# A change to a kernel

A Trainium2 kernel in raw Bass. Each change is traced through the code before it is run; then its result is given, and at the end why.

## The inputs

From the reference program:

~~~python
kernel_name = 'mk_decoder_postln_d1_seqx_r8_61fc00'
~~~

The reference program's inputs, by name, type and shape:

~~~text
x: float32 [4, 256, 256]
ctx_1024: float32 [4, 256, 128]
L0_attn_weight_qkv: float32 [3072, 256]
L0_attn_weight_proj: float32 [256, 2048]
L0_xattn_in_proj_w: float32 [256, 128]
L0_xattn_conv_w: float32 [256, 1, 4]
L0_xattn_conv_b: float32 [256]
L0_xattn_x_proj_w: float32 [40, 256]
L0_xattn_dt_proj_w: float32 [256, 8]
L0_xattn_dt_proj_b: float32 [256]
L0_xattn_A_log: float32 [256, 16]
L0_xattn_D: float32 [256]
L0_ffn_W_up: float32 [256, 256]
L0_ffn_W_down: float32 [256, 256]
L0_ffn_W_gate: float32 [8, 256]
L0_ffn_W_expert: float32 [256, 256]
~~~

## The kernel

This version passes the check below. Parts that the changes do not touch are left out, as marked.

~~~python
from contextlib import ExitStack
import concourse.bass as bass
from concourse import mybir
ALU = mybir.AluOpType
ACT = mybir.ActivationFunctionType
AX = mybir.AxisListType
F32 = mybir.dt.float32
F16 = mybir.dt.float16
BF16 = mybir.dt.bfloat16
I32 = mybir.dt.int32
P = 128
B, S, HID = 4, 256, 256
NH, NKV, D = 16, 4, 128
QPG = NH // NKV
GW = (QPG + 2) * D
NG = B * NKV
T = B * S
KT = HID // P
DM, NS, DC, DTR = 128, 16, 4, 8
DT = 256 // P
NE = 8
EPS = 1e-5
PE, ACTE, DVE, POOL = (mybir.EngineType.PE, mybir.EngineType.Activation, mybir.EngineType.DVE, mybir.EngineType.Pool)
LAG = 2
PE, ACTE, DVE, POOL = (mybir.EngineType.PE, mybir.EngineType.Activation, mybir.EngineType.DVE, mybir.EngineType.Pool)
PE, ACTE, DVE, POOL = (mybir.EngineType.PE, mybir.EngineType.Activation, mybir.EngineType.DVE, mybir.EngineType.Pool)
LAG = 2
W_SCALE = 64.0
QK_OUT = float(D) ** -0.25 / W_SCALE
V_OUT = 1.0 / 16.0
Y_OUT = 1.0 / 256.0
MASKED = -3.0e38
SMALL = 0.01
def batch_group(i):
    return (i // NKV, i % NKV) if isinstance(i, int) else ((i >> 2) & 3, i & 3)
def batch_group(i):
    return (i // NKV, i % NKV) if isinstance(i, int) else ((i >> 2) & 3, i & 3)
def decoder_kernel(nc, xT, x, wqkvT, wpT, ctxT, inT, conv_w, conv_b, xprojT, dtT, dt_b, A_log, D_skip,
                   upT, downT, gateT, expert, out):
    bc_rows = nc.dram_tensor("bc_rows", (2 * NS, T), F32, kind="Internal").ap()
    with ExitStack() as ctx:
        def sb(name, shape, dt=F32):
            return ctx.enter_context(nc.sbuf_tensor(name, shape, dt))
        def sem(name):
            return ctx.enter_context(nc.semaphore(name))
        xT_f = sb("xT_f", [P, KT, T])
        xT_hi = sb("xT_hi", [P, KT, T], F16)
        xT_lo = sb("xT_lo", [P, KT, T], F16)
        wqkv_f = sb("wqkv_f", [P, KT, NKV * GW])
        wqkv_hi = sb("wqkv_hi", [P, KT, NKV * GW], F16)
        wqkv_lo = sb("wqkv_lo", [P, KT, NKV * GW], F16)
        wp_f = sb("wp_f", [P, NH, HID])
        wp_hi = sb("wp_hi", [P, NH, HID], F16)
        wp_lo = sb("wp_lo", [P, NH, HID], F16)
        resid = sb("resid", [P, B * KT, HID])
        q_hi = sb("q_hi", [P, QPG * S], F16)
# ... lines 57 to 66 left out
        rsum = sb("rsum", [P, QPG, 2])
        ident = sb("ident", [P, P])
        ident_b = sb("ident_b", [P, P], BF16)
        mask_f = sb("mask_f", [P, P])
        mask_b = sb("mask_b", [P, P], BF16)
        in_w = sb("in_w", [P, 2 * P])
        cw = sb("cw", [P, DT, DC])
        cb = sb("cb", [P, DT])
        xp_w = sb("xp_w", [P, DT, DTR + 2 * NS])
        dt_w = sb("dt_w", [DTR, 2 * P])
        dtb = sb("dtb", [P, DT])
        a_mat = sb("a_mat", [P, DT, NS])
        d_col = sb("d_col", [P, DT])
        u = sb("u", [P, DT, T])
        dt = sb("dt", [P, DT, T])
        du = sb("du", [P, DT, T])
        y_acc = sb("y_acc", [P, DT, T])
        decay = sb("decay", [P, DT, T])
        drive = sb("drive", [P, DT, T])
        h_st = sb("h_st", [P, DT, B * (S + DC - 1)])
        b_row = sb("b_row", [P, T])
        c_row = sb("c_row", [P, T])
        xdbl = sb("xdbl", [DTR + 2 * NS, T])
        up_w = sb("up_w", [P, KT, HID])
        down_w = sb("down_w", [P, KT, HID])
        gate_w = sb("gate_w", [P, KT, NE])
        exp_w = sb("exp_w", [P, KT, HID])
        stats = sb("stats", [P, 2 * B, 6])
        mv = sb("mv", [P, 2 * B, 2])
        veps = sb("veps", [P, 2 * B])
        rstd = sb("rstd", [P, 2 * B])
        mhalf = sb("mhalf", [P, 2 * B])
        top = sb("top", [P, 2 * B, 8])
        top_d = sb("top_d", [P, 2 * B, 2])
        top_e = sb("top_e", [P, 2 * B, 2])
        top_s = sb("top_s", [P, 2 * B, 1])
        top_r = sb("top_r", [P, 2 * B, 1])
        rw = sb("rw", [P, 2 * B, 2])
        rw_sum = sb("rw_sum", [P, 2 * B, 1])
        ctx_sb = du[:, 0, :]
        x_pad = h_st[:].rearrange("p j (b l) -> p j b l", b=B)
        wq_flat = wqkv_f[:].rearrange("p k n -> p (k n)")
        z_silu = wq_flat[:, 0:2048].rearrange("p (t n) -> p t n", n=HID)
# ... lines 110 to 115 left out
        bank = [ctx.enter_context(nc.psum_tensor(f"bank{n}", [P, 512], F32)) for n in range(8)]
# ... lines 117 to 122 left out
        ctx_loaded, cw_loaded, scanw_loaded, late_loaded = sem("ctx_loaded"), sem("cw_loaded"), sem("scanw_loaded"), sem("late_loaded")
        bc_stored, b_loaded, c_loaded, out_stored = sem("bc_stored"), sem("b_loaded"), sem("c_loaded"), sem("out_stored")
        pad_zeroed, consts, consts_b = sem("pad_zeroed"), sem("consts"), sem("consts_b")
        x_hi_done, x_lo_done, x_rest_lo = sem("x_hi_done"), sem("x_lo_done"), sem("x_rest_lo")
# ... lines 127 to 138 left out
        proj_done, proj_added = sem("proj_done"), sem("proj_added")
        decay_ready, drive_ready, scan_done, hc_ready, acc_done = (sem("decay_ready"), sem("drive_ready"), sem("scan_done"),
                                                                   sem("hc_ready"), sem("acc_done"))
        st_done, mv_done, veps_done, rstd_done = sem("st_done"), sem("mv_done"), sem("veps_done"), sem("rstd_done")
        x1_ready, z_ready, gated_ready, gT_ready, res2_ready = (sem("x1_ready"), sem("z_ready"), sem("gated_ready"),
# ... lines 144 to 148 left out
        block = ctx.enter_context(nc.Block())
        def loop(engine, start, end):
            return nc.Fori(start, end, engines=[engine], hint_back_edge=True)
        @block.sync
        def _(sp):
# ... lines 154 to 158 left out
            sp.dma_start(in_w[:], inT).then_inc(ctx_loaded, 16)
            sp.dma_start(cw[:], conv_w.rearrange("(j p) k -> p j k", p=P)).then_inc(cw_loaded, 16)
            sp.dma_start(wqkv_f[:, :, GW:], wq_v[:, :, GW:]).then_inc(wq_loaded, 16)
            sp.dma_start(xp_w[:], xprojT.rearrange("(j p) n -> p j n", p=P)).then_inc(scanw_loaded, 16)
            sp.dma_start(dt_w[:], dtT).then_inc(scanw_loaded, 16)
            sp.dma_start(a_mat[:], A_log.rearrange("(j p) n -> p j n", p=P)).then_inc(scanw_loaded, 16)
            with nc.allow_non_contiguous_dma(reason="three short columns"):
                sp.dma_start(cb[:], conv_b.rearrange("(j p) -> p j", p=P)).then_inc(scanw_loaded, 16)
                sp.dma_start(dtb[:], dt_b.rearrange("(j p) -> p j", p=P)).then_inc(scanw_loaded, 16)
                sp.dma_start(d_col[:], D_skip.rearrange("(j p) -> p j", p=P)).then_inc(scanw_loaded, 16)
            sp.dma_start(wp_f[:], wpT.rearrange("(h p) n -> p h n", p=P)).then_inc(wp_loaded, 16)
            sp.dma_start(xT_f[:, :, S:], xT_v[:, :, S:]).then_inc(x_rest_loaded, 16)
            sp.dma_start(resid[:], x.rearrange("(t p) n -> p t n", p=P)).then_inc(late_loaded, 16)
            sp.dma_start(up_w[:], upT.rearrange("(k p) n -> p k n", p=P)).then_inc(late_loaded, 16)
            sp.dma_start(down_w[:], downT.rearrange("(k p) n -> p k n", p=P)).then_inc(late_loaded, 16)
            sp.dma_start(gate_w[:], gateT.rearrange("(k p) n -> p k n", p=P)).then_inc(late_loaded, 16)
            sp.dma_start(exp_w[:], expert.rearrange("(k p) n -> p k n", p=P)).then_inc(late_loaded, 16)
            sp.wait_ge(xdbl_done, 2)
            sp.dma_start(bc_rows, xdbl[DTR:, :]).then_inc(bc_stored, 16)
            sp.wait_ge(bc_stored, 16)
            sp.dma_start(b_row[:], bc_rows[0:1, :].broadcast_to((P, T))).then_inc(b_loaded, 16)
            sp.dma_start(c_row[:], bc_rows[NS:NS + 1, :].broadcast_to((P, T))).then_inc(c_loaded, 16)
            with sp.Fori(1, NS) as n:
                sp.wait_ge(drive_ready, 2 * n)
                sp.dma_start(b_row[:], bc_rows[bass.ds(n, 1), :].broadcast_to((P, T))).then_inc(b_loaded, 16)
                sp.wait_ge(hc_ready, 2 * n)
                sp.dma_start(c_row[:], bc_rows[bass.ds(n + NS, 1), :].broadcast_to((P, T))).then_inc(c_loaded, 16)
            out_v = out.rearrange("b (a p) n -> b p a n", p=P)
            for b in range(B):
                sp.wait_ge(y_ready, 2 * b + 2)
                sp.dma_start(out_v[b], res3[:, 2 * b:2 * b + 2, :]).then_inc(out_stored, 16)
            sp.wait_ge(out_stored, 16 * B)
        @block.tensor
        def _(pe):
            def products(o, lhs, rhs, start=True, stop=True, skip=False):
                n = len(lhs)
                for k in range(n):
                    (lh, ll), (rh, rl) = lhs[k], rhs[k]
                    pe.matmul(o, lh, rh, start=start and k == 0, stop=False, skip_group_check=skip)
                    pe.matmul(o, lh, rl, start=False, stop=False, skip_group_check=skip)
                    m = pe.matmul(o, ll, rh, start=False, stop=stop and k == n - 1, skip_group_check=skip)
                return m
            def wq(g, off):
                return [(wqkv_hi[:, k, bass.ds(g * GW + off, D)], wqkv_lo[:, k, bass.ds(g * GW + off, D)]) for k in range(KT)]
            def xt(at, n):
                return [(xT_hi[:, k, bass.ds(at, n)], xT_lo[:, k, bass.ds(at, n)]) for k in range(KT)]
            def q_unit(i, pair):
                b, g = batch_group(i)
                for n in range(2):
                    m = products(ps_qkv[:, n * S:(n + 1) * S], wq(g, (2 * pair + n) * D), xt(b * S, S))
                m.then_inc(qk_ready, 1)
            def k_unit(i):
                b, g = batch_group(i)
                products(ps_qkv[:, 0:S], wq(g, QPG * D), xt(b * S, S)).then_inc(qk_ready, 1)
            def v_unit(i):
                b, g = batch_group(i)
                for t in range(2):
                    m = products(ps_qkv[:, t * D:(t + 1) * D], xt(b * S + t * P, P), wq(g, (QPG + 1) * D))
                m.then_inc(v_ready, 1)
            def scores(i):
                pe.matmul(ps_s0, ident_b[:], mask_b[:].unsqueeze(1).broadcast_to((P, QPG, P)),
                          start=True, stop=False, skip_group_check=True)
                for h in range(QPG):
# ... lines 222 to 224 left out
                for pair in range(2):
                    o = ps_s1[pair]
                    pe.matmul(o[:, :, P:S], ident_b[:], mask_b[:].unsqueeze(1).broadcast_to((P, 2, P)),
                              start=True, stop=False, skip_group_check=True)
                    for n in range(2):
# ... lines 230 to 233 left out
            def transposes(i, h):
                k = 4 * i + h
                pe.wait_ge(probs_ready, k + 1)
                if not (isinstance(k, int) and k < 2):
                    pe.wait_ge(pt_out, k - 1)
                o = ps_pt[h % 2]
                pe.transpose(o[:, 0:P], e_sb[:, h, 0:P], ident[:])
                pe.transpose(o[:, P:2 * P], e_sb[:, h, P:2 * P], ident[:])
                pe.transpose(o[:, 2 * P:3 * P], e_sb[:, h, 2 * P:3 * P], ident[:]).then_inc(pt_ready, 1)
            def pv(i, h):
                k = 4 * i + h
                pe.wait_ge(pt_out, k + 1)
                if h % 2 == 0 and not (isinstance(k, int) and k == 0):
                    pe.wait_ge(o_lo_done, 2 * i + h // 2)
                o = ps_o[:, (h % 2) * S:(h % 2 + 1) * S]
                p_t = pt_sb[:, h % 2, :]
                pe.matmul(o, v_sb[:, 0, :], p_t[:, 0:S], start=True, stop=False, skip_group_check=True)
                pe.matmul(o[:, P:S], v_sb[:, 1, :], p_t[:, S:S + P], start=False, stop=True,
                          skip_group_check=True).then_inc(pv_done, 1)
            def project(i, pair):
                g = batch_group(i)[1]
                pe.wait_ge(o_lo_done, 2 * i + pair + 1)
                if pair == 0 and not (isinstance(i, int) and i == 0):
                    pe.wait_ge(proj_added, i)
                for n in range(2):
                    h = 2 * pair + n
                    w = [t[:, bass.ds(g * QPG + h, 1), :].rearrange("p a n -> p (a n)") for t in (wp_hi, wp_lo)]
                    for a in range(2):
                        m = products(ps_proj[:, a * HID:(a + 1) * HID],
                                     [(o_hi[:, h, a * P:(a + 1) * P], o_lo[:, h, a * P:(a + 1) * P])], [w],
                                     start=(h == 0 and a == 0), stop=(h == QPG - 1), skip=True)
                m.then_inc(proj_done, 1)
            def x_proj(c):
                for j in range(DT):
                    m = pe.matmul(ps_qkv[0:DTR + 2 * NS, :], xp_w[:, j, :], u[:, j, c * 512:(c + 1) * 512],
                                  start=j == 0, stop=j == DT - 1)
                m.then_inc(xp_done, 1)
            def dt_proj(j, c):
                pe.matmul(ps_qkv[:], dt_w[:, j * P:(j + 1) * P], xdbl[0:DTR, c * 512:(c + 1) * 512],
                          start=True, stop=True).then_inc(dtp_done, 1)
            pe.wait_ge(ctx_loaded, 32)
            for j in range(DT):
                for c in range(2):
                    pe.matmul(bank[4 + 2 * j + c][:], in_w[:, j * P:(j + 1) * P], ctx_sb[:, c * 512:(c + 1) * 512],
# ... lines 278 to 289 left out
            pe.wait_ge(pad_done, 4)
            def step(i, last=False, at=lambda place: None):
                transposes(i, 0)
                transposes(i, 1)
                pe.wait_ge(qkv_out, 4 * i + 4)
                at("q01")
                if not last:
                    q_unit(i + 1, 0)
                pv(i, 0)
                pv(i, 1)
                at("pv1")
                transposes(i, 2)
                transposes(i, 3)
                if not last:
                    pe.wait_ge(qkv_out, 4 * i + 5)
                    at("q23")
                    q_unit(i + 1, 1)
                at("pr01")
                project(i, 0)
                at("k")
                if not last:
                    pe.wait_ge(qkv_out, 4 * i + 6)
                    k_unit(i + 1)
                pv(i, 2)
                pv(i, 3)
                at("pv3")
                if not last:
                    pe.wait_ge(qkv_out, 4 * i + 7)
                    pe.wait_ge(exp_done, 4 * i + 4)
                    scores(i + 1)
                    at("v")
                    v_unit(i + 1)
                at("pr23")
                project(i, 1)
                at("end")
            def in_step0(place):
                if place == "q01":
                    pe.wait_ge(wq_lo_done, 2)
                elif place == "pr01":
                    pe.wait_ge(wp_lo_done, 1)
                elif place == "pr23":
                    pe.wait_ge(qkv_out, 8)
                    pe.wait_ge(scanw_loaded, 16 * 6)
                    pe.wait_ge(u_done, 2)
                    x_proj(0)
                elif place == "end":
                    pe.wait_ge(xdbl_done, 1)
                    x_proj(1)
            def in_step1(place):
                if place == "q01":
                    pe.wait_ge(wq_lo_done, 3)
                    pe.wait_ge(xdbl_done, 2)
                elif place == "pr01":
                    pe.wait_ge(wp_lo_done, 2)
                elif place == "pv1":
                    pe.wait_ge(qkv_out, 9)
                    dt_proj(0, 0)
                elif place == "q23":
                    pe.wait_ge(dt_out, 1)
                elif place == "k":
                    pe.wait_ge(qkv_out, 10)
                    dt_proj(0, 1)
                    pe.wait_ge(dt_out, 2)
                elif place == "pv3":
                    pe.wait_ge(qkv_out, 11)
                    dt_proj(1, 0)
                elif place == "v":
                    pe.wait_ge(dt_out, 3)
                elif place == "pr23":
                    pe.wait_ge(qkv_out, 12)
                    dt_proj(1, 1)
                elif place == "end":
                    pe.wait_ge(dt_out, 4)
                    pe.wait_ge(wq_lo_done, NKV)
                    pe.wait_ge(wp_lo_done, NKV)
                    pe.wait_ge(x_rest_lo, 2)
            step(0, at=in_step0)
            step(1, at=in_step1)
            with loop(PE, 2, NG - 1) as i:
                step(i)
            step(NG - 1, last=True)
            pe.wait_ge(late_loaded, 16 * 5)
            for b in range(B):
# ... lines 373 to 377 left out
                m.then_inc(gT_ready, 1)
            pe.wait_ge(proj_added, NG)
            for b in range(B):
                pe.wait_ge(x2_ready, 2 * b + 2)
# ... lines 382 to 398 left out
            for t in range(2 * B):
                o = bank[(5, 6, 7, 0, 1, 2)[t % 6]]
                pe.wait_ge(relu_done, t // 2 + 1 if t < 6 else B)
                if t == 3:
                    pe.wait_ge(relu_done, 3)
# ... lines 404 to 411 left out
        def _(act):
# ... lines 413 to 416 left out
            for c in range(2):
                for j in range(DT):
                    act.wait_ge(in_done, 2 * j + c + 1)
                    act.activation(x_pad[:, j, 2 * c:2 * c + 2, DC - 1:],
                                   bank[4 + 2 * j + c][:].rearrange("p (b l) -> p b l", b=2), ACT.Copy).then_inc(pad_done, 1)
            def qk_high(i, unit):
                act.wait_ge(qk_ready, 3 * i + unit + 1)
                o, n = ((q_hi[:, 0:512], 512), (q_hi[:, 512:1024], 512), (k_hi[:], 256))[unit]
                act.activation(o, ps_qkv[:, 0:n], ACT.Copy, scale=QK_OUT).then_inc(qk_hi, 1)
            def exps(i, h):
                act.wait_ge(max_done, 3 * i + 1)
                if not (isinstance(i, int) and i == 0):
                    act.wait_ge(pt_ready, 4 * i + h - 3)
                act.activation(e_sb[:, h, 0:P], ps_s0[:, h, :], ACT.Exp, bias=negmax[:, h:h + 1], accum_out=esum[:, h, 0:1])
                act.wait_ge(max_done, 3 * i + 2 + h // 2)
                act.activation(e_sb[:, h, P:], ps_s1[h // 2][:, h % 2, :], ACT.Exp, bias=negmax[:, QPG + h:QPG + h + 1],
                               accum_out=esum[:, h, 1:2]).then_inc(exp_done, 1)
            def pt_copy(i, h):
                k = 4 * i + h
                act.wait_ge(pt_ready, k + 1)
                if not (isinstance(k, int) and k < 2):
                    act.wait_ge(pv_done, k - 1)
                act.activation(pt_sb[:, h % 2, :], ps_pt[h % 2][:, 0:3 * P], ACT.Copy).then_inc(pt_out, 1)
            def o_high(i, pair):
                act.wait_ge(pv_done, 4 * i + 2 * pair + 2)
                if not (isinstance(i, int) and i == 0):
                    act.wait_ge(proj_done, 2 * i + pair - 1)
                act.activation(o_hi[:, 2 * pair:2 * pair + 2, :].rearrange("p h s -> p (h s)"), ps_o[:],
                               ACT.Copy).then_inc(o_hi_done, 1)
            def scan_decay(n, j):
                act.wait_ge(scan_done, 2 * n + j + 1)
                act.activation(decay[:, j, :].rearrange("p (b l) -> p b l", b=B)[:, :, 1:],
                               dt[:, j, :].rearrange("p (b l) -> p b l", b=B)[:, :, 1:], ACT.Exp,
                               scale=a_mat[:, j, bass.ds(n, 1)]).then_inc(decay_ready, 1)
            for unit in range(3):
                qk_high(0, unit)
            act.wait_ge(x_rest_loaded, 16)
            act.activation(xT_hi[:, :, S:], xT_f[:, :, S:], ACT.Copy).then_inc(x_hi_done, 1)
            for h in range(QPG):
                exps(0, h)
            def step(i, slot, last=False):
                pt_copy(i, 0)
                pt_copy(i, 1)
                if not last:
                    qk_high(i + 1, 0)
                o_high(i, 0)
                pt_copy(i, 2)
                pt_copy(i, 3)
                slot(0)
                if not last:
                    qk_high(i + 1, 1)
                slot(1)
                if not last:
                    qk_high(i + 1, 2)
                slot(2)
                o_high(i, 1)
                if not last:
                    for h in range(QPG):
                        exps(i + 1, h)
                slot(3)
            def in_step0(slot):
                if slot == 0:
                    act.wait_ge(scanw_loaded, 16 * 6)
                    act.activation(a_mat[:], a_mat[:], ACT.Exp).then_inc(a_exp, 1)
                if slot == 1:
                    act.wait_ge(conv0_done, DC)
                    act.activation(u[:, 0, :], decay[:, 0, :], ACT.Silu, bias=cb[:, 0:1]).then_inc(u_done, 1)
                    act.wait_ge(conv1_done, 2 * DC - 1)
                    act.activation(u[:, 1, :], decay[:, 1, :], ACT.Silu, bias=cb[:, 1:2]).then_inc(u_done, 1)
                if slot == 3:
                    for c in range(2):
                        act.wait_ge(xp_done, c + 1)
                        act.activation(xdbl[:, c * 512:(c + 1) * 512], ps_qkv[0:DTR + 2 * NS, :],
                                       ACT.Copy).then_inc(xdbl_done, 1)
            def dt_copy(j, c):
                act.wait_ge(dtp_done, 2 * j + c + 1)
                w = slice(c * 512, (c + 1) * 512)
                act.activation(decay[:, j, w], ps_qkv[:], ACT.Abs, bias=dtb[:, j:j + 1])
                act.activation(du[:, j, w], ps_qkv[:], ACT.Relu, bias=dtb[:, j:j + 1]).then_inc(dt_out, 1)
            def soft_log(j):
                act.wait_ge(dt_out, 2 * j + 2)
                act.activation(decay[:, j, :], decay[:, j, :], ACT.Exp, scale=-1.0).then_inc(sp_exp, 1)
                act.wait_ge(sp_exp, j + 1)
                act.activation(dt[:, j, :], decay[:, j, :], ACT.Ln, bias=1.0).then_inc(sp_ln, 1)
            def in_step1(slot):
                if slot == 0:
                    dt_copy(0, 0)
                if slot == 1:
                    dt_copy(0, 1)
                if slot == 2:
                    soft_log(0)
                if slot == 3:
                    dt_copy(1, 0)
                    dt_copy(1, 1)
                    soft_log(1)
            step(0, in_step0)
            step(1, in_step1)
            act.wait_ge(a_done, 1)
            act.wait_ge(dt_ready, 2)
            def scan_slots(n):
                return lambda slot: scan_decay(n, slot) if slot < DT else None
            with loop(ACTE, 2, NG - 1) as i:
                step(i, scan_slots(i - LAG))
            step(NG - 1, scan_slots(NG - 1 - LAG), last=True)
            for n in range(NS - LAG, NS):
                for j in range(DT):
                    scan_decay(n, j)
            for b in range(B):
                act.wait_ge(x1_ready, 2 * b + 2)
                act.activation(z_silu[:, 2 * b:2 * b + 2, :], resid[:, 2 * b:2 * b + 2, :], ACT.Silu).then_inc(z_ready, 1)
            for b in range(B):
                act.wait_ge(x2T_ps, b + 1)
                act.activation(x2T[:, :, b * S:(b + 1) * S], bank[4 + b][:].rearrange("p (k s) -> p k s", k=KT),
                               ACT.Copy).then_inc(x2T_ready, 1)
            for b in range(B):
                act.wait_ge(up_done, b + 1)
                act.activation(hidden[:, :, b * S:(b + 1) * S], bank[b][:].rearrange("p (k s) -> p k s", k=KT),
                               ACT.Relu).then_inc(relu_done, 1)
            for b in range(B):
                act.wait_ge(route, 7 * b + 3)
                act.activation(top_e[:, 2 * b:2 * b + 2, :], top_d[:, 2 * b:2 * b + 2, :], ACT.Exp).then_inc(route_exp, 1)
        @block.vector
        def _(dve):
            dve.wait_ge(x_hi_done, 1)
            dve.tensor_tensor(xT_lo[:, :, 0:S], xT_f[:, :, 0:S], xT_hi[:, :, 0:S], ALU.subtract).then_inc(x_lo_done, 1)
            def wq_low(g):
                dve.wait_ge(wq_hi_done, g + 1)
                w = slice(g * GW, (g + 1) * GW)
                dve.scalar_tensor_tensor(out=wqkv_lo[:, :, w], in0=wqkv_f[:, :, w], scalar=W_SCALE, in1=wqkv_hi[:, :, w],
                                         op0=ALU.mult, op1=ALU.subtract).then_inc(wq_lo_done, 1)
            def wp_low(g):
                dve.wait_ge(wp_hi_done, g + 1)
                w = slice(g * QPG, (g + 1) * QPG)
                dve.scalar_tensor_tensor(out=wp_lo[:, w, :], in0=wp_f[:, w, :], scalar=W_SCALE, in1=wp_hi[:, w, :],
                                         op0=ALU.mult, op1=ALU.subtract).then_inc(wp_lo_done, 1)
            def conv_tap(k):
                acc = decay[:, 0, :].rearrange("p (b l) -> p b l", b=B)
                if k == 0:
                    dve.wait_ge(cw_loaded, 16)
                    dve.wait_ge(pad_zeroed, 1)
                    dve.wait_ge(pad_done, 3)
                    dve.tensor_scalar(acc, x_pad[:, 0, :, 0:S], cw[:, 0, 0:1], None, ALU.mult).then_inc(conv0_done, 1)
                else:
                    dve.wait_ge(conv0_done, k)
                    dve.scalar_tensor_tensor(out=acc, in0=x_pad[:, 0, :, k:k + S], scalar=cw[:, 0, k:k + 1], in1=acc,
                                             op0=ALU.mult, op1=ALU.add).then_inc(conv0_done, 1)
            def qkv_low(i, unit):
                dve.wait_ge(qk_hi, 3 * i + unit + 1)
                o, hi, n = ((q_lo[:, 0:512], q_hi[:, 0:512], 512), (q_lo[:, 512:1024], q_hi[:, 512:1024], 512),
                            (k_lo[:], k_hi[:], 256))[unit]
                dve.scalar_tensor_tensor(out=o, in0=ps_qkv[:, 0:n], scalar=QK_OUT, in1=hi, op0=ALU.mult,
                                         op1=ALU.subtract).then_inc(qkv_out, 1)
            def v_copy(i):
                dve.wait_ge(v_ready, i + 1)
                dve.tensor_scalar(v_sb[:].rearrange("p t d -> p (t d)"), ps_qkv[:, 0:2 * D], V_OUT, None,
                                  ALU.mult).then_inc(qkv_out, 1)
            def row_max(i):
                for n, (o, ps) in enumerate(((negmax[:, 0:QPG], ps_s0), (negmax[:, QPG:QPG + 2], ps_s1[0]),
                                             (negmax[:, QPG + 2:], ps_s1[1]))):
                    dve.wait_ge(scores_ready, 3 * i + n + 1)
                    dve.tensor_reduce(o, ps, AX.X, ALU.max, negate=True).then_inc(max_done, 1)
            def normalise_probs(i, h):
                dve.wait_ge(exp_done, 4 * i + h + 1)
                dve.reciprocal(rsum[:, h, :], esum[:, h, :]).then_inc(rsum_ready, 1)
                dve.wait_ge(rsum_ready, 4 * i + h + 1)
                dve.tensor_scalar(e_sb[:, h, 0:P], e_sb[:, h, 0:P], rsum[:, h, 0:1], None, ALU.mult)
                dve.tensor_scalar(e_sb[:, h, P:], e_sb[:, h, P:], rsum[:, h, 1:2], None, ALU.mult).then_inc(probs_ready, 1)
            def add_projection(i):
                dve.wait_ge(proj_done, 2 * i + 2)
                if not (isinstance(i, int) and i == 0):
                    dve.wait_ge(proj_added, i)
                r = resid[:, bass.ds(batch_group(i)[0] * 2, 2), :].rearrange("p a n -> p (a n)")
                dve.scalar_tensor_tensor(out=r, in0=ps_proj[:], scalar=Y_OUT, in1=r, op0=ALU.mult,
                                         op1=ALU.add).then_inc(proj_added, 1)
            def o_low(i, pair):
                dve.wait_ge(o_hi_done, 2 * i + pair + 1)
                dve.tensor_tensor(o_lo[:, 2 * pair:2 * pair + 2, :].rearrange("p h s -> p (h s)"), ps_o[:],
                                  o_hi[:, 2 * pair:2 * pair + 2, :].rearrange("p h s -> p (h s)"),
                                  ALU.subtract).then_inc(o_lo_done, 1)
            def scan(n, j):
                m = 2 * n + j
                dve.wait_ge(decay_ready, m + 1)
                dve.wait_ge(drive_ready, m + 1)
                dve.wait_ge(acc_done, m + 1)
                dve.tensor_tensor_scan(h_st[:, j, 0:T], decay[:, j, :], drive[:, j, :], 0.0, ALU.mult,
                                       ALU.add).then_inc(scan_done, 1)
            def times_c(n, j):
                dve.wait_ge(scan_done, 2 * n + j + 3)
                dve.wait_ge(c_loaded, 16 * n + 16)
                dve.tensor_tensor(h_st[:, j, 0:T], h_st[:, j, 0:T], c_row[:], ALU.mult).then_inc(hc_ready, 1)
            wq_low(0)
            conv_tap(0)
            conv_tap(1)
            qkv_low(0, 0)
            conv_tap(2)
            qkv_low(0, 1)
            conv_tap(3)
            qkv_low(0, 2)
            wq_low(1)
            row_max(0)
            normalise_probs(0, 0)
            v_copy(0)
            normalise_probs(0, 1)
            def step(i, slot, last=False):
                normalise_probs(i, 2)
                normalise_probs(i, 3)
                slot(0)
                if not last:
                    qkv_low(i + 1, 0)
                if not (isinstance(i, int) and i == 0):
                    add_projection(i - 1)
                o_low(i, 0)
                slot(1)
                if not last:
                    qkv_low(i + 1, 1)
                slot(2)
                if not last:
                    qkv_low(i + 1, 2)
                o_low(i, 1)
                slot(3)
                if not last:
                    row_max(i + 1)
                    normalise_probs(i + 1, 0)
                    v_copy(i + 1)
                    normalise_probs(i + 1, 1)
            def series_of(j):
                e, r, small = decay[:, j, :], drive[:, j, :], h_st[:, j, 0:T]
                dve.wait_ge(sp_exp, j + 1)
                dve.tensor_scalar(r, e, 1.0 / 3.0, None, ALU.mult).then_inc(series, 1)
                dve.wait_ge(series, 4 * j + 1)
                dve.scalar_tensor_tensor(out=r, in0=r, scalar=-0.5, in1=e, op0=ALU.add, op1=ALU.mult).then_inc(series, 1)
                dve.wait_ge(series, 4 * j + 2)
                dve.scalar_tensor_tensor(out=r, in0=r, scalar=1.0, in1=e, op0=ALU.add, op1=ALU.mult).then_inc(series, 1)
                dve.tensor_scalar(small, e, SMALL, None, ALU.is_lt).then_inc(series, 1)
                dve.wait_ge(series, 4 * j + 4)
                dve.wait_ge(sp_ln, j + 1)
                dve.copy_predicated(dt[:, j, :], small.bitcast(I32), r).then_inc(dt_log, 1)
                dve.wait_ge(dt_log, j + 1)
                dve.tensor_tensor(dt[:, j, :], dt[:, j, :], du[:, j, :], ALU.add).then_inc(dt_ready, 1)
                dve.memset(decay[:, j, :].rearrange("p (b l) -> p b l", b=B)[:, :, 0:1], 0.0).then_inc(scan_done, 1)
            def in_step0(slot):
                if slot == 0:
                    dve.wait_ge(late_loaded, 16 * 5)
                    wp_low(0)
                if slot == 1:
                    wq_low(2)
                    dve.wait_ge(a_exp, 1)
                    dve.tensor_scalar(a_mat[:], a_mat[:], -1.0, None, ALU.mult).then_inc(a_done, 1)
                if slot == 2:
                    wp_low(1)
            def in_step1(slot):
                if slot == 0:
                    wq_low(3)
                if slot == 1:
                    wp_low(2)
                if slot == 2:
                    wp_low(3)
                if slot == 3:
                    series_of(0)
            def scan_slots(n):
                return lambda slot: (scan, times_c)[slot % 2](n, slot // 2)
            step(0, in_step0)
            step(1, in_step1)
            series_of(1)
            with loop(DVE, 2, NG - 1) as i:
                step(i, scan_slots(i - LAG))
            step(NG - 1, scan_slots(NG - 1 - LAG), last=True)
            add_projection(NG - 1)
            dve.wait_ge(proj_added, NG)
            for n in range(NS - LAG, NS):
                for slot in range(4):
                    scan_slots(n)(slot)
            def moments(buf, nth, ready=None, per=1):
                for t in range(2 * B):
                    if ready is not None:
                        dve.wait_ge(ready, (t // per) + 1)
                    dve.bn_stats(stats[:, t, :], buf[:, t, :]).then_inc(st_done, 1)
                    if t % 2:
                        dve.wait_ge(st_done, 8 * nth + t + 1)
                        for s in (t - 1, t):
                            dve.bn_aggr(mv[:, s, :], stats[:, s, :]).then_inc(mv_done, 1)
            def normalise(buf, nth, done):
                for t in range(2 * B):
                    dve.wait_ge(rstd_done, 4 * nth + t // 2 + 1)
                    dve.tensor_scalar(buf[:, t, :], buf[:, t, :], mv[:, t, 0:1], rstd[:, t:t + 1], ALU.subtract,
                                      ALU.mult).then_inc(done, 1)
            moments(resid, 0)
            normalise(resid, 0, x1_ready)
            dve.wait_ge(acc_done, 2 * NS + 2)
            for b in range(B):
                dve.wait_ge(z_ready, b + 1)
                dve.tensor_tensor(gated[:, 2 * b:2 * b + 2, :], y_acc[:, :, b * S:(b + 1) * S], z_silu[:, 2 * b:2 * b + 2, :],
                                  ALU.mult).then_inc(gated_ready, 1)
            dve.wait_ge(gated_ready, B)
            dve.wait_ge(x1_ready, 2 * B)
# ... lines 712 to 717 left out
            for b in range(B):
# ... lines 719 to 723 left out
                dve.wait_ge(route, n + 2)
                dve.tensor_tensor(top_d[:, two, :], top[:, two, 0:2], top[:, two, 0:1].broadcast_to((P, 2, 2)),
                                  ALU.subtract).then_inc(route, 1)
                dve.wait_ge(route_exp, b + 1)
# ... lines 728 to 730 left out
                dve.wait_ge(route, n + 5)
                dve.tensor_tensor(rw[:, two, :], top_e[:, two, :], top_r[:, two, :].broadcast_to((P, 2, 2)),
                                  ALU.mult).then_inc(route, 1)
                dve.wait_ge(route, n + 6)
                dve.tensor_tensor(rw_sum[:, two, :], rw[:, two, 0:1], rw[:, two, 1:2], ALU.add).then_inc(route, 1)
            dve.wait_ge(x2_ready, 2 * B)
            for t in range(2 * B):
# ... lines 738 to 740 left out
                dve.scalar_tensor_tensor(out=res3[:, t, :], in0=o[:, HID:], scalar=rw_sum[:, t, :], in1=res2[:, t, :],
                                         op0=ALU.mult, op1=ALU.add).then_inc(mix_done, 1)
                dve.wait_ge(mix_done, 2 * t + 1)
                dve.tensor_tensor(res3[:, t, :], o[:, 0:HID], res3[:, t, :], ALU.add).then_inc(mix_done, 1)
# ... lines 745 to 748 left out
        def _(pool):
# ... lines 750 to 761 left out
            def wq_high(g):
                w = slice(g * GW, (g + 1) * GW)
                pool.tensor_scalar(wqkv_hi[:, :, w], wqkv_f[:, :, w], W_SCALE, 1.0, ALU.mult, ALU.mult).then_inc(wq_hi_done, 1)
            def wp_high(g):
                w = slice(g * QPG, (g + 1) * QPG)
                pool.tensor_scalar(wp_hi[:, w, :], wp_f[:, w, :], W_SCALE, 1.0, ALU.mult, ALU.mult).then_inc(wp_hi_done, 1)
            def conv_tap(k):
                acc = decay[:, 1, :].rearrange("p (b l) -> p b l", b=B)
                tap = drive[:, 1, :].rearrange("p (b l) -> p b l", b=B)
                if k == 0:
                    pool.wait_ge(pad_done, 4)
                else:
                    pool.wait_ge(conv1_done, 2 * k - 1)
                pool.tensor_scalar(acc if k == 0 else tap, x_pad[:, 1, :, k:k + S], cw[:, 1, k:k + 1], 1.0, ALU.mult,
                                   ALU.mult).then_inc(conv1_done, 1)
                if k:
                    pool.wait_ge(conv1_done, 2 * k)
                    pool.tensor_tensor(acc, acc, tap, ALU.add).then_inc(conv1_done, 1)
# ... lines 780 to 795 left out
            pool.wait_ge(scanw_loaded, 16 * 6)
            for j in range(DT):
                pool.wait_ge(u_done, j + 1)
                pool.tensor_scalar(y_acc[:, j, :], u[:, j, :], d_col[:, j:j + 1], 1.0, ALU.mult, ALU.mult).then_inc(acc_done, 1)
            for j in range(DT):
                pool.wait_ge(dt_ready, j + 1)
                pool.tensor_tensor(du[:, j, :], dt[:, j, :], u[:, j, :], ALU.mult).then_inc(du_done, 1)
            def drive_in(n, j):
                pool.wait_ge(b_loaded, 16 * n + 16)
                pool.wait_ge(scan_done, 2 * n + j + 1)
                pool.tensor_tensor(drive[:, j, :], du[:, j, :], b_row[:], ALU.mult).then_inc(drive_ready, 1)
            def accumulate(n, j):
                pool.wait_ge(hc_ready, 2 * n + j + 1)
                pool.wait_ge(acc_done, 2 * n + j + 1)
                pool.tensor_tensor(y_acc[:, j, :], y_acc[:, j, :], h_st[:, j, 0:T], ALU.add).then_inc(acc_done, 1)
            pool.wait_ge(du_done, DT)
            for j in range(DT):
                drive_in(0, j)
# ... lines 814 to 819 left out
            for nth in range(3):
                for b in range(B):
                    n = 4 * nth + b
                    two = slice(2 * b, 2 * b + 2)
                    pool.wait_ge(mv_done, 2 * n + 2)
                    pool.tensor_scalar(veps[:, two], mv[:, two, 1], EPS, None, ALU.add).then_inc(veps_done, 1)
                    pool.wait_ge(veps_done, n + 1)
                    pool.tensor_tensor(rstd[:, two], veps[:, two], mhalf[:, two], ALU.pow).then_inc(rstd_done, 1)
def kernel(x, ctx_1024, L0_attn_weight_qkv, L0_attn_weight_proj, L0_xattn_in_proj_w, L0_xattn_conv_w, L0_xattn_conv_b,
# ... lines 829 to 844 left out
    for name, a in layout.items():
        a = np.ascontiguousarray(a)
        arrays[f"in_{name}"] = a
        args.append(nc.dram_tensor(f"in_{name}", a.shape, mybir.dt.from_np(a.dtype), kind="ExternalInput").ap())
    args.append(nc.dram_tensor("out_y", (B, S, HID), F32, kind="ExternalOutput").ap())
# ... lines 850 to 853 left out
~~~

## The check

Each version is built for the chip and then run in the instruction-level simulator with its race detector on. The run must end, and the outputs must be finite and agree with the reference within bounds. A version can fail by a data race, a semaphore race, a deadlock, NaN or inf, wrong values, a read of memory that it has not written, or a refusal by the build. The simulator fills memory that was never written with NaN and refuses most reads of bytes that still belong to an earlier tile. The race detector takes semaphore waits and drains, with what follows from them, as order. Queue order serves between TensorE's matmuls and transposes, except in the row-tile case below; on another engine it does not order a compute instruction's write after an earlier compute instruction's read, whatever the distance. It also counts as data races, when nothing orders them, two engines on one PSUM bank and 32-partition quadrant, reads included; two matmuls from different row tiles of one tiling mode into one bank and quadrant; and two Pool instructions in which different Q7 cores both read or both write the same 16 partitions, the cores being counted from each operand's start partition. A wait on an engine's compute instruction covers its earlier compute instructions. Most reads of SBUF or PSUM bytes last written under another tensor's name are refused, padding included.

## Change 1, to the kernel above

~~~diff
--- before.py
+++ after.py
@@ -22,17 +22,12 @@
 EPS = 1e-5
 PE, ACTE, DVE, POOL = (mybir.EngineType.PE, mybir.EngineType.Activation, mybir.EngineType.DVE, mybir.EngineType.Pool)
 LAG = 2
-PE, ACTE, DVE, POOL = (mybir.EngineType.PE, mybir.EngineType.Activation, mybir.EngineType.DVE, mybir.EngineType.Pool)
-PE, ACTE, DVE, POOL = (mybir.EngineType.PE, mybir.EngineType.Activation, mybir.EngineType.DVE, mybir.EngineType.Pool)
-LAG = 2
 W_SCALE = 64.0
 QK_OUT = float(D) ** -0.25 / W_SCALE
 V_OUT = 1.0 / 16.0
 Y_OUT = 1.0 / 256.0
 MASKED = -3.0e38
 SMALL = 0.01
-def batch_group(i):
-    return (i // NKV, i % NKV) if isinstance(i, int) else ((i >> 2) & 3, i & 3)
 def batch_group(i):
     return (i // NKV, i % NKV) if isinstance(i, int) else ((i >> 2) & 3, i & 3)
 def decoder_kernel(nc, xT, x, wqkvT, wpT, ctxT, inT, conv_w, conv_b, xprojT, dtT, dt_b, A_log, D_skip,
@@ -85,7 +80,7 @@
         drive = sb("drive", [P, DT, T])
         h_st = sb("h_st", [P, DT, B * (S + DC - 1)])
         b_row = sb("b_row", [P, T])
-        c_row = sb("c_row", [P, T])
+        c_row = sb("c_row", [P, 2, T])
         xdbl = sb("xdbl", [DTR + 2 * NS, T])
         up_w = sb("up_w", [P, KT, HID])
         down_w = sb("down_w", [P, KT, HID])
@@ -177,12 +172,19 @@
             sp.dma_start(bc_rows, xdbl[DTR:, :]).then_inc(bc_stored, 16)
             sp.wait_ge(bc_stored, 16)
             sp.dma_start(b_row[:], bc_rows[0:1, :].broadcast_to((P, T))).then_inc(b_loaded, 16)
-            sp.dma_start(c_row[:], bc_rows[NS:NS + 1, :].broadcast_to((P, T))).then_inc(c_loaded, 16)
-            with sp.Fori(1, NS) as n:
-                sp.wait_ge(drive_ready, 2 * n)
-                sp.dma_start(b_row[:], bc_rows[bass.ds(n, 1), :].broadcast_to((P, T))).then_inc(b_loaded, 16)
-                sp.wait_ge(hc_ready, 2 * n)
-                sp.dma_start(c_row[:], bc_rows[bass.ds(n + NS, 1), :].broadcast_to((P, T))).then_inc(c_loaded, 16)
+            sp.dma_start(c_row[:, 0, :], bc_rows[NS:NS + 1, :].broadcast_to((P, T))).then_inc(c_loaded, 16)
+            sp.wait_ge(c_loaded, 16)
+            sp.dma_start(c_row[:, 1, :], bc_rows[NS + 1:NS + 2, :].broadcast_to((P, T))).then_inc(c_loaded, 16)
+            with sp.Fori(1, NS - 2, 2) as n:
+                for m in range(2):
+                    sp.wait_ge(drive_ready, 2 * n + 2 * m)
+                    sp.dma_start(b_row[:], bc_rows[bass.ds(n + m, 1), :].broadcast_to((P, T))).then_inc(b_loaded, 16)
+                    sp.wait_ge(c_loaded, 16 * n + 16 * (m + 1))
+                    sp.wait_ge(hc_ready, 2 * n + 2 * m)
+                    sp.dma_start(c_row[:, m, :], bc_rows[bass.ds(n + (NS + 1 + m), 1), :].broadcast_to((P, T))
+                                 ).then_inc(c_loaded, 16)
+            sp.wait_ge(drive_ready, 2 * NS - 2)
+            sp.dma_start(b_row[:], bc_rows[NS - 1:NS, :].broadcast_to((P, T))).then_inc(b_loaded, 16)
             out_v = out.rearrange("b (a p) n -> b p a n", p=P)
             for b in range(B):
                 sp.wait_ge(y_ready, 2 * b + 2)
@@ -462,28 +464,28 @@
                 o_high(i, 0)
                 pt_copy(i, 2)
                 pt_copy(i, 3)
-                slot(0)
-                if not last:
+                if not last:
+                    slot("q23")
                     qk_high(i + 1, 1)
-                slot(1)
+                slot("k")
                 if not last:
                     qk_high(i + 1, 2)
-                slot(2)
+                slot("o")
                 o_high(i, 1)
                 if not last:
                     for h in range(QPG):
                         exps(i + 1, h)
-                slot(3)
+                slot("end")
             def in_step0(slot):
-                if slot == 0:
+                if slot == "k":
                     act.wait_ge(scanw_loaded, 16 * 6)
                     act.activation(a_mat[:], a_mat[:], ACT.Exp).then_inc(a_exp, 1)
-                if slot == 1:
+                if slot == "o":
                     act.wait_ge(conv0_done, DC)
                     act.activation(u[:, 0, :], decay[:, 0, :], ACT.Silu, bias=cb[:, 0:1]).then_inc(u_done, 1)
                     act.wait_ge(conv1_done, 2 * DC - 1)
                     act.activation(u[:, 1, :], decay[:, 1, :], ACT.Silu, bias=cb[:, 1:2]).then_inc(u_done, 1)
-                if slot == 3:
+                if slot == "end":
                     for c in range(2):
                         act.wait_ge(xp_done, c + 1)
                         act.activation(xdbl[:, c * 512:(c + 1) * 512], ps_qkv[0:DTR + 2 * NS, :],
@@ -499,22 +501,23 @@
                 act.wait_ge(sp_exp, j + 1)
                 act.activation(dt[:, j, :], decay[:, j, :], ACT.Ln, bias=1.0).then_inc(sp_ln, 1)
             def in_step1(slot):
-                if slot == 0:
+                if slot == "q23":
                     dt_copy(0, 0)
-                if slot == 1:
+                if slot == "k":
                     dt_copy(0, 1)
-                if slot == 2:
+                if slot == "o":
                     soft_log(0)
-                if slot == 3:
                     dt_copy(1, 0)
+                if slot == "end":
                     dt_copy(1, 1)
                     soft_log(1)
             step(0, in_step0)
             step(1, in_step1)
+            act.preload_act_table(ACT.Exp)
             act.wait_ge(a_done, 1)
             act.wait_ge(dt_ready, 2)
             def scan_slots(n):
-                return lambda slot: scan_decay(n, slot) if slot < DT else None
+                return lambda slot: scan_decay(n, "ko".index(slot)) if slot in "ko" else None
             with loop(ACTE, 2, NG - 1) as i:
                 step(i, scan_slots(i - LAG))
             step(NG - 1, scan_slots(NG - 1 - LAG), last=True)
@@ -603,7 +606,8 @@
             def times_c(n, j):
                 dve.wait_ge(scan_done, 2 * n + j + 3)
                 dve.wait_ge(c_loaded, 16 * n + 16)
-                dve.tensor_tensor(h_st[:, j, 0:T], h_st[:, j, 0:T], c_row[:], ALU.mult).then_inc(hc_ready, 1)
+                dve.tensor_tensor(h_st[:, j, 0:T], h_st[:, j, 0:T], c_row[:, bass.ds(n & 1, 1), :].rearrange("p a t -> p (a t)"),
+                                  ALU.mult).then_inc(hc_ready, 1)
             wq_low(0)
             conv_tap(0)
             conv_tap(1)
@@ -632,8 +636,8 @@
                 slot(2)
                 if not last:
                     qkv_low(i + 1, 2)
+                slot(3)
                 o_low(i, 1)
-                slot(3)
                 if not last:
                     row_max(i + 1)
                     normalise_probs(i + 1, 0)
@@ -674,18 +678,24 @@
                 if slot == 3:
                     series_of(0)
             def scan_slots(n):
-                return lambda slot: (scan, times_c)[slot % 2](n, slot // 2)
+                def slot(s):
+                    if s >= 2 or not (isinstance(n, int) and n == 0):
+                        (scan, times_c)[s % 2](*((n - 1, 1) if s < 2 else (n, 0)))
+                return slot
             step(0, in_step0)
             step(1, in_step1)
             series_of(1)
-            with loop(DVE, 2, NG - 1) as i:
+            step(LAG, scan_slots(0))
+            with loop(DVE, LAG + 1, NG - 1) as i:
                 step(i, scan_slots(i - LAG))
             step(NG - 1, scan_slots(NG - 1 - LAG), last=True)
             add_projection(NG - 1)
             dve.wait_ge(proj_added, NG)
             for n in range(NS - LAG, NS):
-                for slot in range(4):
-                    scan_slots(n)(slot)
+                for s in range(4):
+                    scan_slots(n)(s)
+            scan(NS - 1, 1)
+            times_c(NS - 1, 1)
             def moments(buf, nth, ready=None, per=1):
                 for t in range(2 * B):
                     if ready is not None:
~~~

### Trace

1. Hunks in order.
 - Duplicate constants and a duplicate `batch_group` go.
 - `c_row` grows from [P, T] to [P, 2, T].
 - SP fills `c_row` in two slots by a loop with step 2, with extra `c_loaded` waits and a tail load of `b_row`.
 - ACT slots become named; in step 0 the `a_mat` Exp and the Silu pair move later, and in step 1 `dt_copy(1, 0)` moves before `o_high(1, 1)`.
 - `act.preload_act_table(ACT.Exp)` is added and ACT `scan_slots` maps "k" and "o" to j.
 - `times_c` reads `c_row` at `n & 1`.
 - DVE `slot(3)` goes before `o_low(i, 1)`.
 - DVE `scan_slots` is skewed by one half; step 2 is peeled and a tail is added.

2. The deletions: each removed line has an identical surviving copy, so no name is lost.

3. Does SBUF still hold 4096 more bytes per partition? The xT, wqkv, wp, resid and q_hi lines give 16384+49152+32768+8192+2048 = 108544. Lines 57 to 66 are left out; the uses name ten buffers (q_lo, k_hi, k_lo, v_sb, e_sb, pt_sb, o_hi, o_lo, negmax, esum), at most 17472 with fp32 where the type is unseen. rsum 32, identities and masks 1536, small weights 2552, six [P, DT, T] buffers 49152, h_st 8288, b_row 4096, c_row 8192, xdbl 4096, MLP weights 6208, statistics 896. The total is 211064. The Trainium skill's SBUF page leaves about 208 KiB = 212992 after the descriptor scratch. It fits by about 1,700 bytes; padding of a few short columns does not use that. Lines 110 to 115 are left out and sit among views.

4. SP rows. The loop runs n = 1, 3, ..., 13.
 - First trip, m=0: b row 1, and c index 1+17 = 18, C row 2, slot 0; m=1: b row 2, index 20-1 = 19, C row 3, slot 1.
 - Middle, n=7: C rows 8 and 9 into slots 0 and 1.
 - Last, n=13: b rows 13 and 14, indices 30 and 31, C rows 14 and 15.
 - The tail loads b row 15 after `drive_ready` 30. Rows 0 and 1 of C come before the loop. Every row is loaded once, and row r is in slot r & 1, which is what `bass.ds(n & 1, 1)` reads.

5. Can a C load overwrite a row still in use? With k = n+m, row k+1 replaces row k-1. The line `sp.wait_ge(hc_ready, 2 * n + 2 * m)` needs 2k products, that is `times_c(k-1, 1)` complete. That holds only if hc_ready counts in row order: DVE issues (0,0), (0,1), (1,0), ... under the skew as well. Ordered.

6. Could two C loads in flight fill one `c_loaded` wait? The DMA page warns of exactly this, since partial completions of a later DMA can fill the count. `sp.wait_ge(c_loaded, 16)` separates the first two, and before row k+1 the wait is 16(k+1), all of rows 0..k: 32 for row 2, 240 for row 15. Only one load is ever in flight. For b_row, `drive_ready` 2k implies that Pool passed `b_loaded` 16k, so the same is true.

7. DVE coverage. Step 2 with n=0 skips s=0 and 1, then runs scan(0,0) and times_c(0,0). The loop i=3..14 has n=1..12: scan(n-1,1), times_c(n-1,1), scan(n,0), times_c(n,0). Step 15 has n=13; then n=14, 15 and the final scan(15,1), times_c(15,1). All 32 pairs appear once, in order. `scan_done` starts at 2 from the memsets, so `2 * n + j + 3` still names scan(n,j).

8. Does the skew make a cycle in the loop? Take i=7, n=5.
 - DVE slot 0, scan(4,1), needs decay_ready 10 (ACT step 6), drive_ready 10 and acc_done 10, the accumulate of (3,1), whose product came in step 6 slot 1.
 - ACT "k", scan_decay(5,0), needs scan_done 11, scan(4,0), from step 6. ACT "o", scan_decay(5,1), needs 12, scan(4,1), from slot 0 of this step, before any QKV low of this step.
 - DVE slot 2, scan(5,0), needs decay_ready 11; "k" comes after qk_high(8,1), whose PE unit needs only qkv_low(8,0), already issued.
 - b row 5 needs drive_ready 10 and, from k=4, hc_ready 8; C row 5 needs hc_ready 8. Both are behind times_c(3,1).
 The Pool loop, lines 814 to 819, is left out. Both natural orders of drive_in(n+1, j) and accumulate(n, j) go through: drive_in(5,1) wants scan(4,1), which waits on nothing later. No cycle in the printed lines.

9. Reuse of h_st, drive and decay: scan(n,j) waits for the accumulate of (n-1,j); drive_in and scan_decay wait for scan(n-1,j). For the delayed scan(0,1), the earlier reader of h_st[:, 1] is `copy_predicated`; it reaches Pool through dt_log, dt_ready and du_done, and returns by drive_ready. Ordered.

10. ACT step 0. DVE slot 1 waits `a_exp`, now after qk_high(1,1). Could that wait for DVE itself? qk_high(1,1) needs q_unit(1,1), which needs qkv_out 5 from qkv_low(1,0), before slot 1; its transposes need probs and pt_out already on the way. It clears. The Silu pair needs conv counts only, and its place after qk_high(1,2) needs qkv_out 6, from the qkv_low after that slot. PE asks for u_done only at "pr23".

11. ACT step 1. `dt_copy(1, 0)` waits for dt_proj(1,0) at "pv3", which needs qkv_out 11. qkv_low(2,2) is before DVE slot 3, so series_of(0), now ahead of o_low(1,1), does not hold it; series_of(0) needs soft_log(0), issued before dt_copy(1,0). pv(1,2) needs o_lo_done 3 from o_low(1,0), earlier. Then o_high(1,1), o_low(1,1). PE "v" wants dt_out 3 before v_unit writes ps_qkv, so the bank is not shared. decay[:, 1] was read by Silu: PE's u_done 2 wait before x_proj orders that with dt_copy through dtp_done.

12. ACT names: "q23" and "end" are not in "ko"; "k" gives 0 and "o" gives 1. The last step skips only "q23", so scan_decay(13, 0 and 1) remain. The preload writes no tensor and increments nothing; the ScalarE page describes table loads as changes of function set only, and which builder names exist is not stated.

13. Operands: the dynamic slice with "p a t -> p (a t)" keeps partition dim 0 and a contiguous 1024 run, the form used for resid; `& 1` on i-3 is like batch_group(i - 1).

14. No fault was found. The riskiest access is the C load over a slot that DVE reads, closed by `sp.wait_ge(hc_ready, 2 * n + 2 * m)`. What remains is the narrow space margin, the preload call and the hidden Pool loop. A pass is forecast.

Verdict before the run: it passes the check (chance of passing: 82 in 100).

### Result

The version passed the check.

## Why change 1 passed

A near version deadlocked:

~~~text
DeadlockException: Deadlock detected!
simulate(): machine quiescent with 47 timeline(s) still parked — deadlock:
  core 0 I-1146: parked on SemWait { wait: SyncWait { sync_type: semaphore, id: 140, ant_name: Some("qk_ready"), wait_mode: sem_ge_imm, wait_value: Some(8), wait_reg: None }, receive_overhead_ns: 8 }
  core 0 I-1475: parked on SemWait { wait: SyncWait { sync_type: semaphore, id: 142, ant_name: Some("qk_hi"), wait_mode: sem_ge_imm, wait_value: Some(8), wait_reg: None }, receive_overhead_ns: 7 }
[cut]
~~~

From that version to this one (the hunks that bear on the fault; 4 others are left out):

~~~diff
--- before.py
+++ after.py
@@ -484,24 +466,25 @@
                 pt_copy(i, 3)
                 if not last:
+                    slot("q23")
                     qk_high(i + 1, 1)
-                slot(0)
+                slot("k")
                 if not last:
                     qk_high(i + 1, 2)
-                slot(1)
+                slot("o")
                 o_high(i, 1)
                 if not last:
                     for h in range(QPG):
                         exps(i + 1, h)
-                slot(2)
+                slot("end")
             def in_step0(slot):
-                if slot == 0:
+                if slot == "k":
                     act.wait_ge(scanw_loaded, 16 * 6)
                     act.activation(a_mat[:], a_mat[:], ACT.Exp).then_inc(a_exp, 1)
-                if slot == 1:
+                if slot == "o":
                     act.wait_ge(conv0_done, DC)
                     act.activation(u[:, 0, :], decay[:, 0, :], ACT.Silu, bias=cb[:, 0:1]).then_inc(u_done, 1)
                     act.wait_ge(conv1_done, 2 * DC - 1)
                     act.activation(u[:, 1, :], decay[:, 1, :], ACT.Silu, bias=cb[:, 1:2]).then_inc(u_done, 1)
-                if slot == 2:
+                if slot == "end":
                     for c in range(2):
                         act.wait_ge(xp_done, c + 1)
@@ -519,11 +502,12 @@
                 act.activation(dt[:, j, :], decay[:, j, :], ACT.Ln, bias=1.0).then_inc(sp_ln, 1)
             def in_step1(slot):
-                if slot == 0:
+                if slot == "q23":
                     dt_copy(0, 0)
-                if slot == 1:
+                if slot == "k":
                     dt_copy(0, 1)
+                if slot == "o":
                     soft_log(0)
-                if slot == 2:
                     dt_copy(1, 0)
+                if slot == "end":
                     dt_copy(1, 1)
                     soft_log(1)
~~~

The easiest place to break is the order of `dt_copy(0, 0)` in ACT step 1. PE's `in_step1` holds `pe.wait_ge(dt_out, 1)` at "q23", just before `q_unit(2, 1)`, the unit that raises `qk_ready` to 8. This version runs `slot("q23")` before `qk_high(i + 1, 1)`, so `dt_copy(0, 0)` supplies dt_out 1 first.

The near version ran `qk_high(2, 1)` ahead of its `slot(0)`. That call waits `qk_ready` for 3·2+1+1 = 8, the parked wait of I-1146. PE wants dt_out 1, whose producer sits behind that wait on ACT's in-order queue. DVE's `qkv_low(2, 1)` waits `qk_hi` 8, the parked wait of I-1475. The message gives semaphores and values; tying them to these calls and to PE's wait, which is not printed, comes from the code.

A second cycle, not run by itself, stood one slot on: `dt_copy(0, 1)` came after `qk_high(2, 2)`, which waits 9, while PE wants dt_out 2 before `k_unit(2)`. Now `slot("k")` precedes that call. The starting kernel also ran `slot(0)` and `slot(1)` before those calls. The rule is from the code: a wait must not precede, on its own queue, the work its supplier awaits.

On a chip. No chip run of this version is shown, and a pass in the simulator leaves that open.

The trace in hindsight. The forecast was right, but its reasons were incomplete. Step 11 is nearest: it follows `dt_copy(1, 0)` and dt_out 3, yet leaves out dt_out 1, where the near version locked, and dt_out 2, the second cycle; step 12 mentions "q23" only for `scan_slots`.

Step 8 is false in "needs only qkv_low(8,0)": in PE's step 7, `q_unit(8, 1)` also stands behind `transposes(7, 3)`, which waits `probs_ready` 32, and `pv(7, 0)`, which waits `o_lo_done` 14. Both are supplied earlier on DVE.

The space total recounts to 211064, with buffer shapes guessed from uses. Step 3 is false in "at most 17472 with fp32 where the type is unseen": that figure counts q_lo, k_hi, k_lo, o_hi and o_lo at two bytes, though their types are not printed either. At fp32 they would add 7168 bytes and pass 212992, so the fit rested on an assumed F16. The pass settles, for this check, the fit, the preload call and the hidden Pool loop.

To carry over. When ACT slots move around QKV evacuations that share a PSUM buffer with side work, check for each PE wait on the side copy that ACT issues that copy before the evacuation whose matmul stands behind the wait.
